# A change to a kernel

A Trainium2 kernel in raw Bass. Each change is traced through the code before it is run; then its result is given, and at the end why.

## The inputs

From the reference program:

~~~python
kernel_name = 'mk_pixart_seq_d2_seqx_r4_b3f794'
~~~

The reference program's inputs, by name, type and shape:

~~~text
x: float32 [2, 1024, 256]
cond_1024: float32 [2, 256]
ctx_1024: float32 [2, 154, 256]
L0_xcond_ln_gamma: float32 [256]
L0_xcond_ln_beta: float32 [256]
L0_xcond_Wq: float32 [256, 256]
L0_xcond_Wk: float32 [256, 256]
L0_xcond_Wv: float32 [256, 256]
L0_xcond_router_W: float32 [768, 3]
L0_xcond_router_b: float32 [3]
L0_xcond_e_w1: float32 [3, 768, 512]
L0_xcond_e_b1: float32 [3, 512]
L0_xcond_e_w2: float32 [3, 512, 256]
L0_xcond_e_b2: float32 [3, 256]
L0_xcond_gate_w1: float32 [768, 256]
L0_xcond_gate_b1: float32 [256]
L0_xcond_gate_w2: float32 [256, 256]
L0_xcond_gate_b2: float32 [256]
L0_xcond_out_w: float32 [256, 256]
L0_xcond_out_b: float32 [256]
L1_xcond_Wq: float32 [256, 256]
L1_xcond_bq: float32 [256]
L1_xcond_Wkv: float32 [256, 512]
L1_xcond_bkv: float32 [512]
L1_xcond_Wp: float32 [256, 256]
L1_xcond_bp: float32 [256]
L1_xcond_Wss_q: float32 [256, 512]
L1_xcond_bss_q: float32 [512]
L1_xcond_Wss_kv: float32 [256, 512]
L1_xcond_bss_kv: float32 [512]
~~~

## The kernel

This version passes the check below. Parts that the changes do not touch are left out, as marked.

~~~python
from contextlib import ExitStack
import concourse.bass as bass
from concourse import mybir
F32 = mybir.dt.float32
F32R = mybir.dt.float32r
ALU = mybir.AluOpType
ACT = mybir.ActivationFunctionType
AX = mybir.AxisListType
P = 128
BATCH, SEQ, D, CTX = 2, 1024, 256, 154
KC = D // P
TILE = 256
NSUB = TILE // P
TPB = SEQ // TILE
NT = BATCH * TPB
TAIL = CTX - P
EXPERTS, RH = 3, 512
ZCOLS = D + EXPERTS * RH
UCOLS = 256
NU = ZCOLS // UCOLS
HEADS, DH = 16, D // 16
PAIRS = HEADS // 2
GROUPS = HEADS // 4
STACK = 96
KROWS = STACK + 4
BROWS = STACK + 4
# ... lines 27 to 30 left out
ERING = 6
# ... lines 32 to 40 left out
C_ID, C_HEAD, C_ROW, C_PAIR, C_GROUP, C_SIGN, C_LOW, C_SEL = 0, 128, 130, 134, 136, 141, 142, 143
C_VEC = 151
BCOLS = 16
MROWS = STACK
# ... lines 45 to 47 left out
NCONST = C_RB + 4
def slot_heads():
    return [2 * (g + GROUPS * (i // 2)) + i % 2 for g in range(GROUPS) for i in range(4)]
def shape_constants(np):
# ... lines 52 to 58 left out
    c[STACK:KROWS, C_PAIR] = (1, 0, 1, 0)
    c[STACK:KROWS, C_PAIR + 1] = (0, 1, 0, 1)
# ... lines 61 to 63 left out
    c[STACK:BROWS, C_SIGN] = (-1, 1, 1, 1)
    for i in range(PAIRS):
        c[(i, 32 + i), C_SEL + i] = 1
    c[64:STACK, C_LOW] = 1
    c[STACK + 1, C_LOW] = 1
    return c
def packed(np, v):
# ... lines 71 to 82 left out
    contexts = np.zeros((BATCH, P, KC, 160), np.float32)
    tokens = np.zeros((P, BATCH, 2, D), np.float32)
    for b in range(BATCH):
# ... lines 86 to 108 left out
STEPS = {
# ... lines 110 to 137 left out
    "scalar": {
# ... lines 139 to 153 left out
        "route": ["pm", "pd"],
        "logit": ["ex"],
        "z": ["t"],
        "h": ["h"],
        "gate": ["g"],
        "xhat": ["xh"],
        "qx": ["x0", "x1"],
        "query": ["q0", "q1"],
        "row": ["h"],
        "score": ["e"],
        "raw": ["v"],
# ... lines 165 to 171 stand in the diff
        "vt": ["l"],
        "w2": ["l"],
        "cb": ["cb"],
        "silu": ["sc"],
        "group": ["b"],
        "mod": ["mod"],
        "bq": ["bq"],
        "keyn": ["var"],
        "key": ["k", "kh", "kl", "v", "vt"],
        "ln": ["var"],
        "att": ["t"],
# ... lines 183 to 201 left out
    "gpsimd": {
        "setup2": ["fill", "ones"],
# ... lines 204 to 214 left out
        "zero": ["h", "l0", "l1"],
# ... lines 216 to 283 left out
SETUP = {
# ... lines 285 to 290 left out
    "fill": (120.23, 120.27, 120.77, 120.82, 121.09, 121.76, 121.98, 127.05, 127.63, 128.86, 129.54, 129.71, 131.45, 131.47),
    "sel": 114.7, "unstack": 105, "bias2": (26.4, 26.7), "zero": 102.7,
# ... lines 293 to 295 left out
def schedule():
# ... lines 297 to 302 left out
    for name in ("setup", "load", "warm"):
# ... lines 304 to 321 left out
    for name in ("zero", "sel", "unstack"):
# ... lines 323 to 325 left out
    for i in range(FILLS):
        place(SETUP["fill"][i], ("fill", i))
    for t in range(NT):
# ... lines 329 to 349 left out
        for c in range(PAIRS):
# ... lines 351 to 375 left out
INSTANCE = {
# ... lines 377 to 381 left out
    "evac": lambda t, j: EXPERTS * t + j - 1, "most": lambda t, u: NSUB * PAIRS * t + u,
# ... lines 383 to 388 left out
def build(nc, a, out):
    with ExitStack() as ctx:
        def sem(name):
            return ctx.enter_context(nc.semaphore(name))
        def psum(name, shape):
            return ctx.enter_context(nc.psum_tensor(name, shape, F32))
        Z = psum("hidden_banks", [P, 2, 512])
# ... lines 396 to 402 left out
        def put(name, shape, dt=F32, offset=None):
            size = 4
            for n in shape[1:]:
                size *= n
            o = at[0] if offset is None else offset
            if offset is None:
                at[0] += (size + 31) // 32 * 32
            return nc.alloc_sbuf_tensor_at(name, shape, dt, offset=o)
# ... lines 411 to 418 left out
            return made + [start]
        CN = put("constants", [P, NCONST])
        ident = CN[:, C_ID:C_ID + P]
        GAM, BET, BQ0, BK = (CN[:, C_VEC + i:C_VEC + i + KC] for i in (V_GAMMA, V_BETA, V_BQ, V_BK))
        CO = CN[:, C_VEC + V_COND:C_VEC + V_COND + BATCH * KC].rearrange("p (b k) -> p k b", k=KC)
        B2T = CN[:, C_VEC + V_B2:C_VEC + V_B2 + EXPERTS * KC].rearrange("p (e k) -> p k e", k=KC)
        BSS = CN[:, C_VEC + V_BSS:C_VEC + V_BSS + 8]
        RW = CN[:, C_RW:C_RW + 18].rearrange("p (k e) -> p k e", e=EXPERTS)
        RB = CN[:, C_RB:C_RB + EXPERTS]
        weights_at = at[0]
        WNh = put("hidden_w_high", [P, KC, ZCOLS], F32R)
# ... lines 430 to 436 stand in the diff
        GWh = put("gate_out_high", [P, KC, D], F32R)
        GWl = put("gate_out_low", [P, KC, D], F32R)
        WQh = put("query_w_high", [P, KC, D], F32R)
        WQl = put("query_w_low", [P, KC, D], F32R)
        WPh = put("proj_w_high", [P, GROUPS, D], F32R)
        WPl = put("proj_w_low", [P, GROUPS, D], F32R)
        A = put("score_w", [P, BATCH, KC, CTX + EXPERTS])
# ... lines 444 to 450 stand in the diff
        BSEL = put("bias_rows", [P, 2 + EXPERTS], F32R)
        columns_at = at[0]
        B2G = put("second_bias_columns", [P, KC, P])
        COT = put("condition_silu", [P, KC, BATCH])
        MOD = put("modulation", [P, 8, BATCH])
        BQ = put("query_bias", [P, KC, BATCH])
        HALF = put("minus_half", [P, NSUB])
        ST0 = put("stats0", [P, NSUB, 6])
        MV0 = put("mean_var0", [P, NSUB, 2])
        RS0 = put("rstd0", [P, NSUB])
        ST1 = put("stats1", [P, NSUB, 6])
# ... lines 462 to 464 left out
        TC = put("condition_tanh", [P, KC, BATCH])
# ... lines 466 to 480 left out
        LT = [put(f"tail_rows{b}", [P, KC, 32]) for b in range(BATCH)]
# ... lines 482 to 485 left out
        keys1_at = keys_at + 4 * PAIRS * 2 * CTX
# ... lines 487 to 490 left out
        assert used1 <= keys1_at + 4 * PAIRS * 2 * CTX
# ... lines 492 to 503 left out
        PTh = put("probs_T_high", [P, 2, TILE], F32R)
        PTl = put("probs_T_low", [P, 2, TILE], F32R)
        PTD = put("probs_T_tail", [P, 2, TILE], F32R)
        EB = put("exps", [P, NSUB, CTX], offset=at[0])
        xhat_at = at[0]
        XH0 = put("x_hat0", [P, NSUB, D])
        NXf = put("normed", [P, KC, TILE])
        PB = put("probs", [P, NSUB, P + STACK])
        GWR, CBF, CBH, _ = run(hidden_at, [("gate_out_raw", [P, KC, D], F32), ("second_bias_full", [P, D], F32),
                                           ("second_bias_high", [P, D], F32R)])
        BR, BRH, BRL, _ = run(high_at, [("hidden_bias", [ZCOLS // BCOLS, BCOLS], F32), ("hidden_bias_high", [ZCOLS // BCOLS, BCOLS], F32R),
                                        ("hidden_bias_low", [ZCOLS // BCOLS, BCOLS], F32R)])
# ... lines 516 to 522 stand in the diff
            ("sums_spread", [P, GROUPS, TILE], F32), ("outs_high", [P, GROUPS, TILE], F32R),
            ("outs_low", [P, GROUPS, TILE], F32R)])
        SDL, AHL, ALL, _ = run(weights_at, [
            ("last_sums_spread", [P, GROUPS, TILE], F32), ("last_outs_high", [P, GROUPS, TILE], F32R),
            ("last_outs_low", [P, GROUPS, TILE], F32R)])
        DUP = put("outs_twice", [P, GROUPS, TILE], offset=outs_at - 4 * GROUPS * TILE)
        DUPL = put("last_outs_twice", [P, GROUPS, TILE], offset=weights_at + 2 * 4 * GROUPS * TILE)
        SDN, AHN, ALN, spare = run(weights_at + 4 * KC * ZCOLS, [
            ("next_sums_spread", [P, GROUPS, TILE], F32), ("next_outs_high", [P, GROUPS, TILE], F32R),
            ("next_outs_low", [P, GROUPS, TILE], F32R)])
        DUPN = put("next_outs_twice", [P, GROUPS, TILE], offset=spare - 4 * GROUPS * TILE)
        SUMF = put("last_sums_first", [P, TILE], offset=spare)
        assert spare + 4 * TILE <= weights_at + 2 * 4 * KC * ZCOLS
        QSL, RAWL, spare = run(experts_at, [
            ("last_query_stack", [STACK, PAIRS, TILE], F32R), ("last_outs_and_sums", [P, GROUPS, TILE], F32)])
# ... lines 538 to 541 left out
        NMS, SELT, SELB, after = run(weights_at + 2 * 4 * KC * ZCOLS + 4 * ZCOLS, [
            ("max_halves", [MROWS, 2, TILE], F32R), ("head_rows_of_tails", [MROWS, PAIRS // 2, P], F32R), ("head_rows", [MROWS, PAIRS], F32R)])
        assert after <= weights_at + 2 * 4 * KC * ZCOLS + 2 * 4 * ZCOLS
# ... lines 545 to 547 left out
        XH2, KX, K1, after = run(R1, [("x_hat2", [P, 2, D], F32), ("ctx_mod_T", [P, KC, 224], F32),
                                      ("keys1", [P, KC, KCOLS], F32)])
        keep = R1 + 3 * 4 * KC * TILE
        assert after <= keep
        KMH, KML, VTM, after = run(keep, [("keys1_high", [P, KC, 2, CTX], F32R), ("keys1_low", [P, KC, 2, CTX], F32R),
                                          ("tail_values", [P, D], F32)])
        assert after <= exps_at
        WPR = put("proj_w_raw", [P, GROUPS, D], offset=exps_at)
        at[0] = max(end1, end2)
        setup_at = at[0]
        CXL = put("context_tokens", [P, BATCH, 2, D])
        QL = put("queries_low", [P, KC, TILE], F32R, offset=at[0])
        WQR = put("query_w_raw", [P, KC, D])
        XH1, NMH, NML, _ = run(setup_at, [("x_hat1", [P, NSUB, D], F32), ("max_high", [HEADS, TILE], F32R),
# ... lines 562 to 570 stand in the diff
            steps_of[id(made)] = STEPS[engine][stage]
            return made
        (tensor_cv, tensor_ck, tensor_fold, tensor_vw, tensor_vt, tensor_w2, tensor_cb, tensor_mod, tensor_bq,
         tensor_keyx, tensor_key, tensor_bias2, tensor_norm, tensor_att, tensor_prob, tensor_logit, tensor_z,
         tensor_p, tensor_qx, tensor_query, tensor_most, tensor_row, tensor_score, tensor_value, tensor_proj,
         tensor_last) = (
            step_sem("tensor", s) for s in STEPS["tensor"])
        (scalar_cv, scalar_ck, scalar_fold, scalar_gsplit, scalar_unit, scalar_vw, scalar_vt, scalar_w2,
         scalar_silu, scalar_split, scalar_keyx, scalar_bias2, scalar_norm, scalar_low, scalar_att,
         scalar_route, scalar_logit, scalar_z, scalar_h, scalar_gate, scalar_xhat, scalar_qx, scalar_query,
         scalar_row, scalar_score, scalar_raw, scalar_out) = (
            step_sem("scalar", s) for s in STEPS["scalar"])
        (vector_setup, vector_bias1, vector_fold, vector_vw, vector_vt, vector_w2, vector_cb, vector_silu,
# ... lines 584 to 591 left out
        vector_results = sem("vector_results")
        gpsimd_part = sem("gpsimd_part")
        small_loaded = sem("small_loaded")
        fold_loaded = [sem(f"fold{u}_loaded") for u in range(1, NU)]
        gate_w_loaded = sem("gate_w_loaded")
        first_loaded = [sem(f"first{i}_loaded") for i in range(3)]
        bias_placed = sem("bias_placed")
        x_loaded = [sem(f"x_slot{i}_loaded") for i in range(SLOTS)]
        unit_loaded = [sem(f"unit_ring{i}_loaded") for i in range(URING)]
        hidden_bias_loaded = sem("hidden_bias_loaded")
        out_w_loaded = sem("out_w_loaded")
        broadcasts_loaded = sem("broadcasts_loaded")
        modulation_w_loaded = sem("modulation_w_loaded")
        kv_w_loaded = sem("kv_w_loaded")
        context_tokens_loaded = sem("context_tokens_loaded")
        value_b_loaded = sem("value_b_loaded")
        query_w_loaded = sem("query_w_loaded")
        proj_low_made = sem("proj_low_made")
        proj_w_loaded = sem("proj_w_loaded")
        again_loaded = [sem(f"again_ring{i}_loaded") for i in range(2)]
        keys_placed = [sem(f"keys{b}_placed") for b in range(BATCH)]
# ... lines 613 to 618 stand in the diff
                return INSTANCE[key[0]](*key[1:])
            return key[1]
        def upto(semaphore, key, step):
            names = steps_of[id(semaphore)]
            return instance(key) * len(names) + names.index(step) + 1
        ring_of = ring_users()
        class Count:
            n = 0
            def one(self):
                self.n += 1
                return 1
        for e in STEPS:
# ... lines 631 to 644 left out
        def raw(ap):
            return ap.bitcast(F32)
        def row_source(t, h):
            if t < LAST:
                return NMH[:, :], NML[:, :], HEADS
            return NMS[0:PAIRS, h, :], NMS[32:32 + PAIRS, h, :], PAIRS
# ... lines 651 to 660 left out
        def stack_of(t):
            return QSL if t == LAST else QS
# ... lines 663 to 676 left out
        def _(sp):
            def unit_load(u):
                if u >= URING:
                    sp.wait_ge(tensor_vw, upto(tensor_vw, ("vw", 0, u - URING), "m"))
                    sp.wait_ge(tensor_vt, upto(tensor_vt, ("vt", u - URING), "m"))
                    sp.wait_ge(gpsimd_unit, upto(gpsimd_unit, ("unit", u - URING), "l"))
                sp.dma_start(U[:, u % URING, :, :], a["units"][u]).then_inc(unit_loaded[u % URING], 16)
            def fold_load(u):
                sp.dma_start(W2T[:, u - 1, :, :], a["folds"][:, u - 1, :, :]).then_inc(fold_loaded[u - 1], 16)
            def load(key):
                sp.dma_start(FW0[:, :], a["first"][:, 0, :]).then_inc(first_loaded[0], 16)
                sp.dma_start(FW1[:, :], a["first"][:, 1, :]).then_inc(first_loaded[1], 16)
                sp.dma_start(CN[:, :], a["small"]).then_inc(small_loaded, 16)
                sp.dma_start(X[:, 0, :, :], tokens_of(a["x"], 0)).then_inc(x_loaded[0], 16)
# ... lines 691 to 696 stand in the diff
                        row = STACK + 2 + i
                        sp.dma_start(raw(VWD[row:row + 1, b, :]), raw(part[:, :])).then_inc(bias_placed, 16)
                unit_load(2)
                sp.dma_start(OW[:, :, :], a["out_w"]).then_inc(out_w_loaded, 16)
                sp.dma_start(GWR[:, :, :], a["gate_out"]).then_inc(gate_w_loaded, 16)
                sp.dma_start(CBF[0:32, :], a["gate_rows"]).then_inc(broadcasts_loaded, 16)
                sp.dma_start(OB[:, :], a["out_b"].partition_broadcast(P)).then_inc(broadcasts_loaded, 16)
                unit_load(3)
                fold_load(1)
                unit_load(4)
                fold_load(2)
# ... lines 708 to 721 left out
                        sp.wait_ge(tensor_vw, upto(tensor_vw, ("vw", 0, u), "m"))
                        sp.wait_ge(tensor_vt, upto(tensor_vt, ("vt", u), "m"))
                        sp.wait_ge(gpsimd_unit, upto(gpsimd_unit, ("unit", u), "l"))
                    sp.dma_start(WPR[:, :, :], a["proj_w"]).then_inc(proj_w_loaded, 16)
                    return
                sp.wait_ge(tensor_mod, upto(tensor_mod, ("mod", MODS - 1), "mod"))
                for t in range(2, SLOTS):
                    sp.dma_start(X[:, t, :, :], tokens_of(a["x"], t)).then_inc(x_loaded[t], 16)
            def pair_keys(key):
                b = key[1]
                sp.wait_ge(vector_key, upto(vector_key, key, "kl"))
# ... lines 733 to 740 stand in the diff
                                     raw(part[32 * r:32 * r + 32, :, :, :])).then_inc(keys_placed[b], 16)
            def stack(key):
                t, r = key[1:]
                sp.wait_ge(vector_query, upto(vector_query, ("query", t), "q1"))
                if t == LAST:
                    sp.wait_ge(tensor_p, upto(tensor_p, ("p", LAST, NU - 1), "p"))
                elif t:
                    sp.wait_ge(tensor_score, upto(tensor_score, ("score", t - 1, 3 * r + 2), "s"))
# ... lines 749 to 754 stand in the diff
            def row(key):
                t, h = key[1:]
                if t == LAST:
                    return
                sp.wait_ge(vector_row, upto(vector_row, key, "l"))
                high, low, rows = row_source(t, h)
                for j in range(2):
                    for i, part in enumerate((high, low)):
                        dst = STACK + 2 * i + j
                        sp.dma_start(raw(QS[dst:dst + 1, :, :]), raw(part[rows // 2 * j:rows // 2 * j + rows // 2, :])).then_inc(
                            maxima_placed, 16)
            def unstack(key):
                sp.wait_ge(gpsimd_zero, upto(gpsimd_zero, key, "l1"))
                for r in range(GROUPS):
                    rows = slice(32 * r, 32 * r + 32)
                    sp.dma_start(raw(LKH[rows, :, r, :]), raw(KS[1][0:32, 2 * r:2 * r + 2, :, :].rearrange("p f j n -> p f (j n)"))).then_inc(
                        last_keys_placed, 16)
                    for f in range(KC):
                        sp.dma_start(raw(LKL[f][rows, r, :]),
                                     raw(KS[1][64:STACK, 2 * r + f, :, :].rearrange("p j n -> p (j n)"))).then_inc(last_keys_placed, 16)
# ... lines 775 to 795 left out
            parts = {"load": load, "late": late, "stack": stack, "row": row, "proj": proj, "last": last, "reload": reload, "again": again, "key": pair_keys, "unstack": unstack}
# ... lines 797 to 800 left out
        def _(act):
            def setup(key):
# ... lines 803 to 806 left out
            def context_v(key):
                b = key[1]
                act.wait_ge(tensor_cv, upto(tensor_cv, key, "v"))
                act.wait_ge(vector_setup, upto(vector_setup, ("setup", 0), "fill"))
# ... lines 811 to 825 left out
                u = key[1]
                act.wait_ge(unit_loaded[u % URING], 16 * (u // URING + 1))
                nc.scalar.copy(WNh[:, :, unit_columns(u)], U[:, u % URING, 0:KC, :]).then_inc(scalar_unit, 1)
            def gate_split(key):
                act.wait_ge(gate_w_loaded, 16)
                nc.scalar.copy(GWh[:, :, :], GWR[:, :, :]).then_inc(scalar_gsplit, 1)
            def context_w(key):
                b, u = key[1:]
                act.wait_ge(tensor_vw, upto(tensor_vw, key, "m"))
                if b:
                    act.wait_ge(tensor_z, upto(tensor_z, ("z", AGAIN, u), "z"))
                nc.scalar.copy(VWh[:, unit_columns(u)], w_bank(b, u)).then_inc(scalar_vw, 1)
# ... lines 838 to 843 stand in the diff
                    nc.scalar.copy(VWD[0:32, b, unit_columns(u)], tail).then_inc(scalar_vt, 1)
                act.wait_ge(scalar_vt, upto(scalar_vt, key, "h1"))
                nc.scalar.copy(VWD[32:64, :, unit_columns(u)], raw(VWD[0:32, :, unit_columns(u)])).then_inc(scalar_vt, 1)
            def w2(key):
                u = key[1]
                act.wait_ge(tensor_w2, upto(tensor_w2, key, "m"))
                nc.scalar.mul(W2h[:, 2 * (u - 1):2 * u, :], halves(V0[:, :]), 0.25).then_inc(scalar_w2, 1)
            def split(key):
                high, full, loaded = ((WQh, WQR, query_w_loaded), (WPh, WPR, proj_w_loaded))[key[1]]
                act.wait_ge(loaded, 16)
                nc.scalar.copy(high[:, :, :], full[:, :, :]).then_inc(scalar_split, 1)
            def expert_bias(key):
                i = key[1]
                act.wait_ge(tensor_bias2, upto(tensor_bias2, key, "m"))
# ... lines 858 to 863 stand in the diff
            def keyx(key):
                b = key[1]
                act.wait_ge(tensor_keyx, upto(tensor_keyx, key, "t"))
                act.wait_ge(vector_mod, upto(vector_mod, ("mod", MODS - 1), "mod"))
                act.wait_ge(tensor_vt, upto(tensor_vt, ("vt", NU - 1), "m"))
                act.wait_ge(gpsimd_unit, upto(gpsimd_unit, ("unit", NU - 1), "l"))
                for m in range(KC):
                    nc.scalar.activation(KX[:, m, 0:CTX], S[:, 0, 160 * m:160 * m + CTX], ACT.Identity,
                                         scale=MOD[:, 4 + m, b:b + 1], bias=MOD[:, 6 + m, b:b + 1])
                    nc.scalar.activation(KX[:, m, CTX:CTX + TAIL], S[:, 0, 160 * m + P:160 * m + CTX], ACT.Identity,
                                         scale=MOD[:, 4 + m, b:b + 1], bias=MOD[:, 6 + m, b:b + 1]).then_inc(scalar_keyx, 1)
            def norm(key):
# ... lines 876 to 894 left out
            def route(key):
# ... lines 896 to 900 left out
                nc.scalar.copy(PTD[0:STACK, t % 2, :], H[0:STACK, TILE:2 * TILE]).then_inc(scalar_route, 1)
# ... lines 902 to 970 left out
            def score(key):
                t, w = key[1:]
                if w >= ERING:
                    act.wait_ge(tensor_value, upto(tensor_value, ("value", t, (w - ERING) // 3), "v"))
# ... lines 975 to 979 left out
                nc.scalar.activation(E[:, w % ERING, :], S[:, ring_of[key][0], :], ACT.Exp).then_inc(scalar_score, 1)
# ... lines 981 to 993 left out
            parts = {"setup": setup, "silu": silu, "cv": context_v, "ck": context_k, "fold": fold, "gsplit": gate_split, "unit": unit, "vw": context_w, "vt": context_tail,
# ... lines 995 to 1001 left out
        def _(dve):
# ... lines 1003 to 1007 left out
                dve.wait_ge(vector_results, results.n)
                for s, rows in chunks:
                    v.bn_aggr(mean_var[0:rows, s, :], stats[0:rows, s, :]).then_inc(vector_results, results.one())
                dve.wait_ge(vector_results, results.n)
                v.tensor_scalar(mean_var[:, :, 1], mean_var[:, :, 1], EPS, None, ALU.add).then_inc(own_sem, 1)
            tokens = [(s, P) for s in range(NSUB)]
            def split_low(dst, full, high):
                return v.tensor_tensor(dst, full, raw(high), ALU.subtract)
            def setup(key):
                v.memset(PB[:, :, :], 0.0).then_inc(vector_setup, 1)
                v.memset(HALF[:, :], -0.5)
# ... lines 1019 to 1024 stand in the diff
                dve.wait_ge(vector_results, results.n)
                split_low(BRL[:, :], BR[:, :], BRH[:, :]).then_inc(vector_bias1, 1)
            def silu(key):
                dve.wait_ge(scalar_silu, upto(scalar_silu, key, "tc"))
                v.scalar_tensor_tensor(out=COT[:, :, :], in0=TC[:, :, :], scalar=1.0, in1=CO[:, :, :],
                                       op0=ALU.add, op1=ALU.mult).then_inc(vector_silu, 1)
# ... lines 1031 to 1039 stand in the diff
                v.memset(B2G[:, :, 0:32], 0.0)
                v.tensor_copy(B2G[:, :, 32:P].rearrange("p k (e n) -> p k e n", e=EXPERTS),
                              B2T[:, :, :].unsqueeze(3).to_broadcast([P, KC, EXPERTS, 32])).then_inc(vector_group, 1)
            def mod(key):
                i = key[1]
                m = slice(2 * i, 2 * i + 2)
                dve.wait_ge(tensor_mod, upto(tensor_mod, key, "mod"))
                dve.wait_ge(vector_group, upto(vector_group, ("group", 0), "b"))
                v.scalar_tensor_tensor(out=MOD[:, m, :], in0=S[:, i % 2, 0:2 * BATCH].rearrange("p (m b) -> p m b", m=2),
                                       scalar=0.5, in1=BSS[:, m].unsqueeze(2).to_broadcast([P, 2, BATCH]),
                                       op0=ALU.mult, op1=ALU.add).then_inc(vector_mod, 1)
            def query_bias(key):
# ... lines 1052 to 1055 left out
                v.tensor_tensor(BQ[:, :, :], S[:, 1, 0:KC * BATCH].rearrange("p (f b) -> p f b", f=KC),
                                BQ0[:, :].unsqueeze(2).to_broadcast([P, KC, BATCH]), ALU.add).then_inc(vector_bq, 1)
            def fold(key):
                b = key[1]
                if b == 0:
                    dve.wait_ge(small_loaded, 16)
                    dve.wait_ge(vector_setup, upto(vector_setup, ("setup", 0), "fill"))
# ... lines 1063 to 1065 left out
                v.tensor_copy(VRF[0:STACK, 1, 0:EXPERTS], S[0:STACK, 0, 4:4 + EXPERTS]).then_inc(vector_results, results.one())
# ... lines 1067 to 1070 left out
                split_low(VRC[64:STACK, b, 1, 0:4], VRF[64:STACK, 1, :], VRC[64:STACK, b, 1, 0:4]).then_inc(vector_fold, 1)
# ... lines 1072 to 1076 left out
            def context_tail(key):
                u = key[1]
                rows = slice(STACK, STACK + 2)
                for b in range(BATCH):
                    tail, anchor = tail_bank(u)[32 * b:32 * b + 32, 0:UCOLS], tail_bank(u)[64 + 32 * b:66 + 32 * b, 0:UCOLS]
                    dve.wait_ge(scalar_vt, upto(scalar_vt, key, f"h{b}"))
                    v.tensor_tensor(VWD[64:STACK, b, unit_columns(u)], tail, raw(VWD[0:32, b, unit_columns(u)]), ALU.subtract)
                    last = v.scalar_tensor_tensor(out=VWD[rows, b, unit_columns(u)], in0=anchor, scalar=CN[rows, C_LOW:C_LOW + 1],
                                                  in1=raw(VWD[rows, b, unit_columns(u)]), op0=ALU.mult, op1=ALU.subtract)
# ... lines 1086 to 1091 left out
            def bias_out(key):
# ... lines 1093 to 1100 left out
                v.scalar_tensor_tensor(out=CB[:, :], in0=raw(CBH[:, :]), scalar=CN[:, C_HEAD:C_HEAD + 1], in1=CBF[:, :],
# ... lines 1102 to 1110 left out
            def pair_keys(key):
# ... lines 1112 to 1120 left out
                else:
                    dve.wait_ge(keys_placed[0], 16 * (3 * GROUPS + 1))
# ... lines 1123 to 1129 left out
                for f in range(KC):
                    for j in range(2):
                        last = v.tensor_scalar(KMH[:, f, j, :], K1[:, f, P * j:P * j + CTX], CN[:, C_HEAD + j:C_HEAD + j + 1],
# ... lines 1133 to 1135 left out
                for f in range(KC):
                    for j in range(2):
                        last = v.scalar_tensor_tensor(out=KML[:, f, j, :], in0=K1[:, f, P * j:P * j + CTX],
                                                      scalar=CN[:, C_HEAD + j:C_HEAD + j + 1],
# ... lines 1140 to 1146 left out
                for i in range(2):
                    last = v.tensor_scalar(VT[b][:, i::2, 0:DH], VTM[:, :].rearrange("p (h r) -> p h r", r=DH)[:, i::2, :],
                                           CN[:, C_ROW + i:C_ROW + i + 1], None, ALU.mult)
# ... lines 1150 to 1154 left out
            def att(key):
# ... lines 1156 to 1162 left out
                v.tensor_tensor(LG[:, :, :], bank[:, :, CTX:CTX + EXPERTS],
                                RC[:, b, :].unsqueeze(1).to_broadcast([P, NSUB, EXPERTS]), ALU.add).then_inc(vector_att, 1)
# ... lines 1165 to 1168 left out
            def route(key):
# ... lines 1170 to 1172 left out
                split_low(PTD[32:64, t % 2, :], H[32:64, TILE:2 * TILE], PTD[32:64, t % 2, :]).then_inc(vector_route, 1)
# ... lines 1174 to 1260 left out
            def most(key):
# ... lines 1262 to 1264 left out
                first, step = (c, PAIRS) if t < LAST else (8 * (c // 4) + c % 4, 4)
# ... lines 1266 to 1295 left out
            def outs_low(key):
# ... lines 1297 to 1300 left out
                v.scalar_tensor_tensor(out=both[:, g, :], in0=raw(high[:, g, :]), scalar=CN[:, C_HEAD + 1:C_HEAD + 2], in1=twice[:, g, :],
# ... lines 1302 to 1311 left out
            parts = {"setup": setup, "bias1": hidden_bias, "silu": silu, "group": groups, "fold": fold,
                     "vw": context_w, "vt": context_tail, "w2": w2, "cb": bias_out, "mod": mod, "bq": query_bias, "keyn": keyn, "key": pair_keys, "ln": ln,
# ... lines 1314 to 1320 left out
        def _(pool):
# ... lines 1322 to 1324 left out
            def setup_values(key):
                p = nc.gpsimd
                p.memset(MV2[:, :, :], 1.0)
                for b in range(BATCH):
# ... lines 1329 to 1333 left out
                for b in range(BATCH):
                    for g in range(GROUPS):
                        p.memset(VA[b][:, 4 * g:4 * g + 4, DH + 4 * g:DH + 4 * g + 4], 1.0)
                        last = p.tensor_copy(VT[b][:, 4 * g:4 * g + 4, DH + 4 * g:DH + 4 * g + 4],
                                             CN[:, C_ROW:C_ROW + 4].unsqueeze(2).to_broadcast([P, 4, 4]))
# ... lines 1339 to 1375 left out
            def select(key):
# ... lines 1377 to 1379 left out
                p.tensor_copy(SELB[:, :], CN[0:MROWS, C_SEL:C_SEL + PAIRS])
                for j in range(2):
                    first = C_SEL + PAIRS // 2 * j
                    last = p.tensor_copy(SELT[:, :, 64 * j:64 * j + 64],
                                         CN[0:MROWS, first:first + PAIRS // 2].unsqueeze(2).to_broadcast([MROWS, PAIRS // 2, 64]))
# ... lines 1385 to 1408 left out
            def prob(key):
# ... lines 1410 to 1413 left out
                else:
                    pool.wait_ge(vector_setup, upto(vector_setup, ("setup", 0), "fill"))
                scale = SM0[:, 2, :].unsqueeze(2)
                nc.gpsimd.tensor_tensor(PB[:, :, 0:P], EB[:, :, 0:P], scale.to_broadcast([P, NSUB, P]), ALU.mult)
                nc.gpsimd.tensor_tensor(PB[:, :, P:P + STACK].rearrange("p s (j n) -> p s j n", j=3)[:, :, :, 0:TAIL],
                                        EB[:, :, P:CTX].unsqueeze(2).to_broadcast([P, NSUB, 3, TAIL]),
                                        scale.unsqueeze(3).to_broadcast([P, NSUB, 3, TAIL]), ALU.mult).then_inc(gpsimd_prob, 1)
            def split(key):
# ... lines 1422 to 1428 left out
                nc.gpsimd.tensor_scalar(low_[:, :, :], full[:, :, :], CN[:, C_HEAD:C_HEAD + 1], None, ALU.mult).then_inc(gpsimd_split, 1)
# ... lines 1430 to 1443 left out
            parts = {"setup2": setup_values, "gsplit": gate_split, "unit": unit, "split": split, "keyn": keyn, "ln": ln, "norm": norm, "prob": prob,
                     "low": low, "h": hidden, "qn": qn, "zero": zeros, "sel": select, "sum": sums}
# ... lines 1446 to 1449 left out
        def _(pe):
            mm = nc.tensor.matmul
            def exact(out_, left, right, start, stop, skip=False):
                (lh, ll), (rh, rl) = left, right
                mm(out_, lh, rh, start=start, stop=False, skip_group_check=skip)
                mm(out_, ll, rh, start=False, stop=False, skip_group_check=skip)
                return mm(out_, lh, rl, start=False, stop=stop, skip_group_check=skip)
            def plain(out_, pairs):
                for i, (l, r) in enumerate(pairs):
                    last = mm(out_, l, r, start=(i == 0), stop=(i == len(pairs) - 1))
# ... lines 1460 to 1465 left out
            def warm_up(key):
                pe.wait_ge(vector_setup, upto(vector_setup, ("setup", 0), "zero"))
                for _ in range(WARM):
                    mm(halves(Z[:, 1, :])[:, :, 0:P], PB[:, 0, 0:P], PB[:, :, 0:P], start=True, stop=True)
# ... lines 1470 to 1480 left out
            def fold(key):
# ... lines 1482 to 1496 left out
                plain(S[:, 0, 8:8 + EXPERTS], [(CO[:, k, b:b + 1].to_broadcast([P, P]), RW[:, 2 * KC + k, :])
# ... lines 1498 to 1514 left out
            def context_tail(key):
# ... lines 1516 to 1522 left out
                for k in range(KC):
                    for b in range(BATCH):
                        mm(tail_bank(u)[32 * b:32 * b + 32, 0:UCOLS], LT[b][:, k, :], U[:, u % URING, KC + k, :],
                           start=(k == 0), stop=(k == KC - 1))
                    for b in range(BATCH):
                        last = mm(tail_bank(u)[64 + 32 * b:96 + 32 * b, 0:UCOLS], CO[:, k, b:b + 1].to_broadcast([P, 32]),
# ... lines 1529 to 1547 left out
            def mod(key):
# ... lines 1549 to 1557 left out
                for j in range(2):
                    m = 2 * (i % 2) + j
                    last = plain(S[:, i % 2, BATCH * j:BATCH * j + BATCH],
                                 [(WSS[:, w, k, P * m:P * m + P], COT[:, k, :]) for k in range(KC)])
                last.then_inc(tensor_mod, 1)
            def query_bias(key):
# ... lines 1564 to 1566 left out
                for f in range(KC):
                    last = plain(S[:, 1, BATCH * f:BATCH * f + BATCH],
                                 [(WQR[:, k, P * f:P * f + P], MOD[:, 2 + k, :]) for k in range(KC)])
                last.then_inc(tensor_bq, 1)
            def keyx(key):
# ... lines 1572 to 1576 left out
                for k in range(KC):
                    pe.transpose(S[:, 0, 160 * k:160 * k + P], XH2[:, 0, P * k:P * k + P], ident)
                    last = pe.transpose(S[:, 0, 160 * k + P:160 * k + CTX], XH2[0:TAIL, 1, P * k:P * k + P],
                                        CN[0:TAIL, C_ID:C_ID + TAIL])
                last.then_inc(tensor_keyx, 1)
            def pair_keys(key):
# ... lines 1583 to 1596 left out
            def expert_bias(key):
# ... lines 1598 to 1602 left out
                for j in range(2 - i):
                    e = 1 + 2 * i + j
                    last = mm(V0[:, D * j:D * j + D], BSEL[:, e:e + 1].to_broadcast([P, P]), CB[:, :], start=True, stop=True)
# ... lines 1606 to 1628 left out
            def prob(key):
                t = key[1]
                pe.wait_ge(gpsimd_prob, upto(gpsimd_prob, key, "p"))
                for s in range(NSUB):
                    pe.transpose(H[:, P * s:P * s + P], PB[:, s, 0:P], ident)
                    last = pe.transpose(H[0:STACK, TILE + P * s:TILE + P * s + P], PB[:, s, P:P + STACK], ident)
                last.then_inc(tensor_prob, 1)
            def logit(key):
                t = key[1]
                b = t // TPB
                pe.wait_ge(vector_route, upto(vector_route, ("route", t), "dl"))
                for s in range(NSUB):
                    c = slice(P * s, P * s + P)
                    mm(H[:, 8 * s:8 * s + 8], PTh[:, t % 2, c], VRC[:, b, 0, :], start=(s == 0), stop=False, skip_group_check=True)
                    mm(H[:, 8 * s:8 * s + 4], PTl[:, t % 2, c], VRC[:, b, 0, 0:4], start=False, stop=False, skip_group_check=True)
                    last = mm(H[:, 8 * s:8 * s + 4], PTD[0:STACK, t % 2, c], VRC[0:STACK, b, 1, 0:4], start=False, stop=True,
                              skip_group_check=True)
                last.then_inc(tensor_logit, 1)
            def hidden_half(t, u, i):
                c = slice(UCOLS * u + P * i, UCOLS * u + P * i + P)
                half = Z[:, hidden_bank(t, u), TILE * i:TILE * i + TILE]
                for m in range(KC):
# ... lines 1651 to 1657 stand in the diff
                if u == 0:
                    pe.wait_ge(gpsimd_low, upto(gpsimd_low, ("low", t), "n"))
                    pe.wait_ge(vector_route, upto(vector_route, ("route", t), "dl"))
                if t == 0:
                    pe.wait_ge(gpsimd_unit, upto(gpsimd_unit, ("unit", u), "l"))
                    pe.wait_ge(vector_vw, upto(vector_vw, ("vw", 0, u), "l"))
                    pe.wait_ge(vector_vt, upto(vector_vt, ("vt", u), "l"))
                    if u == 0:
                        pe.wait_ge(vector_group, upto(vector_group, ("group", 0), "b"))
                        pe.wait_ge(bias_placed, 16 * 2 * BATCH)
                elif t == AGAIN + 1:
# ... lines 1669 to 1677 left out
            def second(key):
# ... lines 1679 to 1695 left out
                for i in range(2):
                    wh, wl = (GWh[:, i, :], GWl[:, i, :]) if u == 0 else (W2h[:, 2 * (u - 1) + i, :], W2l[:, 2 * (u - 1) + i, :])
                    for s in range(NSUB):
# ... lines 1699 to 1702 left out
                        if u % 2 == 0 and i == 1 and (t < PLAIN or u == 0):
                            last = mm(bank, BSEL[:, j:j + 1].to_broadcast([P, P]), CB[:, :], start=False, stop=True, skip_group_check=True)
# ... lines 1705 to 1742 left out
            def most(key):
# ... lines 1744 to 1752 left out
                if u == 0 and t % TPB == 0:
                    pe.wait_ge(keys_placed[b], 16 * (3 * GROUPS + 1))
# ... lines 1755 to 1761 left out
                else:
                    mm(bank, QS[0:STACK, c, P * s:P * s + P],
                       KS[b][0:STACK, c, :, :].rearrange("p j n -> p (j n)"), start=True, stop=True).then_inc(tensor_most, 1)
            def row(key):
                t, h = key[1:]
                rows = row_source(t, h)[2]
                pe.wait_ge(vector_most, upto(vector_most, ("most", t, NSUB * PAIRS * (h + 1) // parts_of(t) - 1), "s"))
                ring_free(key)
                for s in range(NSUB):
                    last = pe.transpose(S[0:rows, ring_of[key][0], P * s:P * s + P], MX[:, s, rows * h:rows * h + rows], ident)
                last.then_inc(tensor_row, 1)
            def score(key):
                t, w = key[1:]
                b = t // TPB
                g, i = divmod(w, 3)
                if t == LAST:
                    if w % (SCORES // 2) == 0:
                        pe.wait_ge(vector_row, upto(vector_row, ("row", LAST, w // (SCORES // 2)), "l"))
                    if i == 0:
# ... lines 1781 to 1786 stand in the diff
                    k0 = (P * j + 2 * TAIL * j) if i < 2 else LAST_TAIL
                    left = KS[b][:, c, :, :].rearrange("p j n -> p (j n)")[:, k0:k0 + P]
                    bank = S[:, ring_of[key][0], TILE * j:TILE * j + TILE]
                    if t < LAST:
                        last = mm(bank, left, QS[:, c, :], start=True, stop=True)
                        continue
                    mm(bank, left[0:STACK, :], QSL[:, c, :], start=True, stop=False)
                    k = c % 4 + 4 * j
                    maxima = SELB[:, k:k + 1].to_broadcast([MROWS, P]) if i < 2 else SELT[:, c % 4, :]
                    last = mm(bank, maxima, NMS[:, g // 2, :], start=False, stop=True)
                last.then_inc(tensor_score, 1)
            def value(key):
# ... lines 1799 to 1811 left out
                for i in range(4):
                    mm(V0[32 * i:32 * i + 32, TILE * (g % 2):TILE * (g % 2) + TILE], VA[b][:, 4 * g + i, :],
                       E[:, (w + i // 2) % ERING, TILE * (i % 2):TILE * (i % 2) + TILE], start=True, stop=False)
                for i in range(4):
                    last = mm(V0[32 * i:32 * i + 32, TILE * (g % 2):TILE * (g % 2) + TILE], VT[b][:, 4 * g + i, :],
                              E[:, (w + 2) % ERING, TILE * (i // 2):TILE * (i // 2) + TILE], start=False, stop=True)
                last.then_inc(tensor_value, 1)
            def proj_part(t, s, groups):
                both = out_tiles(t)[2]
                c = slice(P * s, P * s + P)
                for g in groups:
                    mm(proj_bank(t, s), both[:, g, c], WPh[:, g, :], start=(g == 0), stop=False)
                    last = mm(proj_bank(t, s), both[:, g, c], WPl[:, g, :], start=False, stop=(g == GROUPS - 1))
                    if g == 0:
                        mm(proj_bank(t, s), BSEL[:, 1 + EXPERTS:2 + EXPERTS].to_broadcast([P, P]), CB[:, :], start=False, stop=False)
# ... lines 1827 to 1848 left out
            def fill(key):
                if key[1] == 0:
                    pe.wait_ge(vector_evac, upto(vector_evac, ("evac", LAST, EXPERTS), "o"))
                for _ in range(4):
                    mm(O[:, 0:TILE], WPh[:, 0, 0:P], WPh[:, 0, :], start=True, stop=True)
            parts = {"warm": warm_up, "fill": fill, "cv": context_v, "ck": context_k, "fold": fold, "vw": context_w, "vt": context_tail, "w2": w2, "cb": bias_out, "mod": mod, "bq": query_bias,
                     "keyx": keyx, "key": pair_keys, "bias2": expert_bias, "norm": norm, "att": att, "prob": prob, "logit": logit,
# ... lines 1856 to 1860 left out
def kernel(**inputs):
# ... lines 1862 to 1869 left out
    out = nc.dram_tensor("out", (BATCH, SEQ, D), F32, kind="ExternalOutput").ap()
# ... lines 1871 to 1873 left out
~~~

## The check

Each version is built for the chip and then run in the instruction-level simulator with its race detector on. The run must end, and the outputs must be finite and agree with the reference within bounds. A version can fail by a data race, a semaphore race, a deadlock, NaN or inf, wrong values, a read of memory that it has not written, or a refusal by the build. The simulator fills memory that was never written with NaN and refuses most reads of bytes that still belong to an earlier tile.

## Change 1, to the kernel above

~~~diff
--- before.py
+++ after.py
@@ -165,7 +165,7 @@
         "out": ["h"],
     },
     "vector": {
-        "setup": ["zero", "fill"],
+        "setup": ["zero", "fill", "pad"],
         "bias1": ["b"],
         "fold": ["VR", "RC"],
         "vw": ["l"],
@@ -430,7 +430,7 @@
         WNl = put("hidden_w_low", [P, KC, ZCOLS], F32R)
         VWh = put("context_w_high", [P, ZCOLS], F32R)
         VWl = put("context_w_low", [P, ZCOLS], F32R)
-        VWD = put("context_w_tail", [BROWS, BATCH, ZCOLS], F32R)
+        VWD = put("context_w_tail", [P, BATCH, ZCOLS], F32R)
         experts_at = at[0]
         W2h = put("expert_out_high", [P, 2 * (NU - 1), D], F32R)
         W2l = put("expert_out_low", [P, 2 * (NU - 1), D], F32R)
@@ -444,7 +444,7 @@
         VRC = put("router_context", [P, BATCH, 2, 8], F32R)
         RC = put("router_const", [P, BATCH, EXPERTS])
         keys_at = at[0]
-        KS = [put(f"pair_keys{b}", [KROWS, PAIRS, 2, CTX], F32R) for b in range(BATCH)]
+        KS = [put(f"pair_keys{b}", [P, PAIRS, 2, CTX], F32R) for b in range(BATCH)]
         VA = [put(f"head_values{b}", [P, HEADS, 2 * DH]) for b in range(BATCH)]
         VT = [put(f"head_values_tail{b}", [P, HEADS, 2 * DH]) for b in range(BATCH)]
         CB = put("second_bias", [P, D], F32R)
@@ -516,7 +516,7 @@
         R1 = at[0]
         QH, XQh, XQl, QS, E, RAW, SUM, end1 = run(R1, [
             ("queries_high", [P, KC, TILE], F32R), ("query_in_high", [P, KC, TILE], F32R), ("query_in_low", [P, KC, TILE], F32R),
-            ("query_stack", [KROWS, PAIRS, TILE], F32R), ("exp_ring", [P, ERING, 512], F32),
+            ("query_stack", [P, PAIRS, TILE], F32R), ("exp_ring", [P, ERING, 512], F32),
             ("outs_and_sums", [P, GROUPS, TILE], F32), ("sums", [P, TILE], F32)])
         exps_at = R1 + 3 * 4 * KC * TILE + 4 * PAIRS * TILE
         SD, AH, AL, outs_at = run(exps_at, [
@@ -562,9 +562,10 @@
                                           ("max_low", [HEADS, TILE], F32R)])
         bias_at = at[0]
         BV = put("value_bias_row", [P, D])
-        PP = put("pair_rows", [KROWS, 2, CTX], F32R)
+        PP = put("pair_rows", [P, 2, CTX], F32R)
         BX = put("expert_bias", [P, 2, D], offset=bias_at)
         BX3 = put("expert_bias3", [P, D], offset=columns_at)
+        PP_ZEROS = PP[KROWS:P, :, :].rearrange("p j n -> p (j n)")[:, 0:TILE]
         steps_of = {}
         def step_sem(engine, stage):
             made = sem(f"{engine}_{stage}")
@@ -613,6 +614,7 @@
         pair_placed = [sem(f"query_pairs{r}_placed") for r in range(GROUPS)]
         maxima_placed = sem("maxima_placed")
         last_keys_placed = sem("last_keys_placed")
+        queries_padded = sem("queries_padded")
         stored = sem("stored")
         def instance(key):
             if key[0] in INSTANCE:
@@ -691,6 +693,7 @@
                 sp.dma_start(SCW2[:, :, :], a["query_score_w"]).then_inc(first_loaded[2], 16)
                 unit_load(0)
                 unit_load(1)
+                sp.wait_ge(vector_setup, upto(vector_setup, ("setup", 0), "pad"))
                 sp.wait_ge(vector_bias1, upto(vector_bias1, ("bias1", 0), "b"))
                 for i, part in enumerate((BRH, BRL)):
                     for b in range(BATCH):
@@ -733,8 +736,8 @@
                 sp.wait_ge(vector_group, upto(vector_group, ("group", 0), "b"))
                 if b:
                     sp.wait_ge(tensor_w2, upto(tensor_w2, ("w2", NU - 1), "m"))
-                sp.dma_start(raw(KS[b][STACK:KROWS, :, :, :]),
-                             raw(PP[STACK:KROWS, :, :]).unsqueeze(1).to_broadcast([KROWS - STACK, PAIRS, 2, CTX])).then_inc(keys_placed[b], 16)
+                sp.dma_start(raw(KS[b][STACK:P, :, :, :]),
+                             raw(PP[STACK:P, :, :]).unsqueeze(1).to_broadcast([P - STACK, PAIRS, 2, CTX])).then_inc(keys_placed[b], 16)
                 for r in range(GROUPS):
                     for j, part in enumerate((KMH, KMH, KML)):
                         sp.dma_start(raw(KS[b][32 * j:32 * j + 32, 2 * r:2 * r + 2, :, :]),
@@ -749,6 +752,9 @@
                 else:
                     sp.wait_ge(keys_placed[1], 16 * (3 * GROUPS + 1))
                     sp.wait_ge(vector_key, upto(vector_key, ("key", 1), "vt"))
+                if t == 0 and r == 0:
+                    sp.dma_start(raw(QS[KROWS:P, :, :]), raw(PP_ZEROS).unsqueeze(1).to_broadcast([P - KROWS, PAIRS, TILE])).then_inc(
+                        queries_padded, 16)
                 for j, part in enumerate((QH, QL, QH)):
                     sp.dma_start(raw(stack_of(t)[32 * j:32 * j + 32, 2 * r:2 * r + 2, :]),
                                  raw(part[32 * r:32 * r + 32, :, :])).then_inc(pair_placed[r], 16)
@@ -838,6 +844,8 @@
             def context_tail(key):
                 u = key[1]
                 act.wait_ge(tensor_vt, upto(tensor_vt, key, "m"))
+                if u == 0:
+                    act.wait_ge(vector_setup, upto(vector_setup, ("setup", 0), "pad"))
                 for b in range(BATCH):
                     tail, anchor = tail_bank(u)[32 * b:32 * b + 32, 0:UCOLS], tail_bank(u)[64 + 32 * b:66 + 32 * b, 0:UCOLS]
                     nc.scalar.copy(VWD[STACK:STACK + 2, b, unit_columns(u)], anchor)
@@ -858,6 +866,7 @@
                 if i:
                     nc.scalar.copy(BX3[:, :], V0[:, 0:D]).then_inc(scalar_bias2, 1)
                     return
+                act.wait_ge(queries_padded, 16)
                 act.wait_ge(keys_placed[1], 16 * (3 * GROUPS + 1))
                 act.wait_ge(vector_key, upto(vector_key, ("key", 1), "vt"))
                 nc.scalar.copy(BX[:, :, :], halves(V0[:, :])).then_inc(scalar_bias2, 1)
@@ -1019,6 +1028,7 @@
                 for b in range(BATCH):
                     v.memset(LT[b][:, :, :], 0.0)
                 v.memset(VRF[:, :, :], 0.0).then_inc(vector_setup, 1)
+                v.memset(raw(VWD[STACK:P, :, :]), 0.0).then_inc(vector_setup, 1)
             def hidden_bias(key):
                 dve.wait_ge(hidden_bias_loaded, 16)
                 v.tensor_copy(BRH[:, :], BR[:, :]).then_inc(vector_results, results.one())
@@ -1031,9 +1041,9 @@
             def groups(key):
                 dve.wait_ge(small_loaded, 16)
                 dve.wait_ge(vector_setup, upto(vector_setup, ("setup", 0), "fill"))
-                v.tensor_copy(PTD[STACK:BROWS, :, :], CN[STACK:BROWS, C_SIGN:C_SIGN + 1].unsqueeze(2).to_broadcast([BROWS - STACK, 2, TILE]))
+                v.tensor_copy(PTD[STACK:P, :, :], CN[STACK:P, C_SIGN:C_SIGN + 1].unsqueeze(2).to_broadcast([P - STACK, 2, TILE]))
                 for j in range(2):
-                    v.tensor_copy(PP[STACK:KROWS, j, :], CN[STACK:KROWS, C_PAIR + j:C_PAIR + j + 1].to_broadcast([KROWS - STACK, CTX]))
+                    v.tensor_copy(PP[STACK:P, j, :], CN[STACK:P, C_PAIR + j:C_PAIR + j + 1].to_broadcast([P - STACK, CTX]))
                 scales = BSS[:, :].rearrange("p (w i m) -> p w i m", w=2, i=2)[:, :, 0, :]
                 v.tensor_scalar(scales, scales, 1.0, None, ALU.add)
                 v.tensor_copy(BSEL[:, :], CN[:, C_GROUP:C_GROUP + 2 + EXPERTS])
@@ -1651,7 +1661,7 @@
                     exact(half, (WNh[:, m, c], WNl[:, m, c]), (NXh[:, t % 2, m, :], NXl[:, t % 2, m, :]), m == 0, False)
                 b = t // TPB
                 exact(half, (VWh[:, c], VWl[:, c]), (PTh[:, t % 2, :], PTl[:, t % 2, :]), False, False)
-                return mm(half, VWD[0:BROWS, b, c], PTD[0:BROWS, t % 2, :], start=False, stop=True)
+                return mm(half, VWD[:, b, c], PTD[:, t % 2, :], start=False, stop=True)
             def hidden_first(key):
                 t, u = key[1:]
                 g = NU * t + u
@@ -1781,6 +1791,8 @@
                         pe.wait_ge(pair_placed[g], 16 * 3 * (t + 1))
                 elif w == 0:
                     pe.wait_ge(maxima_placed, 16 * 4 * (t + 1))
+                    if t == 0:
+                        pe.wait_ge(queries_padded, 16)
                 ring_free(key)
                 for j in range(2):
                     c = 2 * g + (i if i < 2 else j)
~~~

### Trace

1. Hunks in order.
- `STEPS["vector"]["setup"]` gains a third step "pad" (`vector_setup`).
- `VWD` grows from 100 to 128 partitions.
- `KS[b]` grows from 100 to 128 partitions.
- `QS` grows from 100 to 128 partitions.
- `PP` grows to 128 partitions; new view `PP_ZEROS` = `PP[100:128]`, first 256 of 308 columns.
- New semaphore `queries_padded`.
- SP `load`: waits for "pad" before the bias-row DMAs into `VWD`.
- SP `pair_keys`: broadcast DMA `PP[96:128]` into `KS[b][96:128]`.
- SP `stack` (0,0): new DMA `PP_ZEROS` into `QS[100:128]`, +16 on `queries_padded`.
- ACT `context_tail`: waits for "pad" at u = 0.
- ACT `expert_bias` i = 0: waits for `queries_padded` >= 16.
- DVE `setup`: `v.memset(raw(VWD[STACK:P, :, :]), 0.0)`, +1 on `vector_setup`.
- DVE `groups`: `PTD` and `PP` copies widen to rows 96:128.
- PE `hidden_half`: last matmul contracts 128 rows of `VWD` and `PTD`.
- PE `score`: waits for `queries_padded` at t = 0, w = 0.

2. `vector_setup` counts. The increments are the `PB` memset (1), the `VRF` memset (2) and the new `VWD` memset (3). With instance 0, `upto` gives 1 for "zero", 2 for "fill", 3 for "pad". The old waits keep their values and 3 is reached once.

3. Space. `put` forms `size` from `shape[1:]` only, so a larger partition count moves no offset. Could rows 100:128 of these byte ranges belong to another live tensor? Every SBUF tensor is allocated by column offset, so only aliases of the same range matter; they are taken in steps 4, 6, 7 and 8.

4. `VWD` writers of rows 96:128. The memset covers 96:128 for both batches and all 1792 columns. Later writers are the SP DMAs to `row = STACK + 2 + i` (98, 99) and ACT `nc.scalar.copy(VWD[STACK:STACK + 2, b, unit_columns(u)], anchor)` (96, 97). SP waits `vector_setup` >= 3 before its DMAs. ACT waits >= 3 at u = 0, and u = 1 to 6 follow that wait on the same queue. DVE `context_tail` reads and writes rows 96:98 after `dve.wait_ge(scalar_vt, ...)`, which follows the ACT wait. Both waiting streams depend on DVE `setup`, whose printed lines hold no wait, so no cycle forms. `VWD` ends at `experts_at`; `NMS`, `SELT`, `SELB` start at `weights_at + 2*4*KC*ZCOLS + 4*ZCOLS`, which is `VWl`, and the assert bounds them below `VWD`. No printed alias lands on it.

5. Is the memset legal? Start partition 96 with 32 partitions is one whole quadrant. The destination goes through `raw`, so float32 zeros land in a float32r tile that a float32r matmul then reads. The printed DMAs already fill `VWD`, `KS` and `QS` through `raw`, but a DMA is not a DVE write; whether the build demands a float32r writer from a compute engine, the Trainium skill does not say. Zero is exact in either format. This stays open as a build risk. The DVE neighbours, the `VRF` memset before and the `BRH` copy after, touch other bytes.

6. `groups`. `PTD[96:128]` takes `CN[96:128, C_SIGN]`; the printed constant is `c[STACK:BROWS, C_SIGN] = (-1, 1, 1, 1)`. `PP[96:128, j]` takes `C_PAIR + j`, printed only for rows 96:100. `CN` is loaded whole, `[P, NCONST]`, under `small_loaded`, so rows 100:128 are written. Lines 52 to 63 are left out; whether they set rows 100:128 of columns 134, 135, 141 is not printed. The other writers of `PTD` stop at row 96 (`PTD[0:STACK, t % 2, :]`, `PTD[32:64, ...]`). `vector_group` is raised on the last instruction of `groups`; the Trainium skill, "PSUM — Partial Sum Buffer", states that the VectorE queue is strict FIFO, and the widened copies sit in the positions of the old ones.

7. Hidden matmul. Rows 0:100 are as before. Rows 100:128 give `VWD` zero times a finite `PTD` constant, so the sum is unchanged. Order at t = 0: PE waits `vector_vt` (DVE, after the memset), and at u = 0 `vector_group` and `bias_placed` >= 64. Both new row ranges are written before the first read.

8. `KS[b][96:128]`. Still one DMA, so `keys_placed[b]` totals 16 * (1 + 12) = 208 = `16 * (3 * GROUPS + 1)`. The SP line `sp.wait_ge(vector_group, ...)` precedes it, closing the read of `PP`. The byte range is that of the old DMA, whose neighbours fill rows 0:96 under the same waits, including `tensor_w2` for b = 1. Setup aliases of that range are therefore retired on all their rows by those waits. The pool `zero` step is left out.

9. New `QS` DMA, source. `PP[100:128]` is `[28, 2, 154]`, contiguous 308, cut to 256, broadcast to `[28, 8, 256]`, equal to `QS[100:128, :, :]`. The Trainium skill, "DMA: Bandwidth & Descriptors", allows a repeated source and warns that only the full 16 means landed; both waits use 16 and there is one increment. The `PP` write is ordered by the earlier `vector_group` wait on SP. `BX` at `bias_at` is 2048 bytes, covering `BV` (1024) and the first 1024 bytes of `PP`, exactly the bytes `PP_ZEROS` reads. Does `nc.scalar.copy(BX...)` overwrite them early? `act.wait_ge(queries_padded, 16)` stands before it.

10. Does that wait deadlock? The DMA sits behind `sp.wait_ge(vector_query, ("query", 0) "q1")`, which needs tile 0's query, and that passes through ACT. So ACT must reach its ("query", 0) work before ("bias2", 0), or ACT stops on a DMA that needs ACT. `SETUP` places "bias2" at (26.4, 26.7); the time of ("query", 0) is in left-out lines. A printed hint: `QL` aliases `WQR`, and `BX` already waits for `keys_placed[1]` and ("key", 1) "vt", the same two waits as `stack` at t = 0, so both lie after the key stage. `BX` is expert bias for j = 1 and 2, and `second` adds that bias by matmul only when `t < PLAIN or u == 0`, so `BX` serves later tiles. The relative order is not printed.

11. New `QS` DMA, destination. `QS` starts at R1 + 3*2048 = `keep`, where `KMH`, `KML` (2464 bytes each) and `VTM` (1024) lie, 5952 of 8192 bytes. Their last readers are the key DMAs and the `VT` writes. The t = 0 branch waits `keys_placed[1]` >= 208 and "vt" directly above the new DMA; `keys_placed[0]` was awaited by DVE before batch 1's keys were written. Rows 100:128 are disjoint from `stack` (0:96) and `row` (96 to 99).

12. Score. For t = 0 to 6, `left` = `KS[b][:, c]` and `QS[:, c, :]` now both have 128 rows; extra rows multiply `PP[100:128]` values by `PP_ZEROS`, zero when those constant rows are zero. PE waits `queries_padded` at (0, 0); `keys_placed[b]` is awaited in `most`. Do rows 100:128 of `QS` survive? `SD`, `AH`, `AL` start at `exps_at` = `keep` + 8192, and `DUP` at `outs_at` − 4096 lies inside that run, past `QS`. For t = 7, `left[0:STACK, :]` with `QSL` is unchanged.

13. Weighing. No printed line yields a race, an unwritten read or a miscount. Open possibilities, in order met: a build refusal of the `raw` memset (step 5), a hang from the schedule order (step 10), wrong values from nonzero constant rows (step 6); none follows from printed code. The riskiest new access is the `PP_ZEROS` read against the `BX` write, closed by `act.wait_ge(queries_padded, 16)`. The forecast is a pass.

Verdict before the run: it passes the check (chance of passing: 62 in 100).

### Result

The version passed the check. It also gave the right result on a Trainium2 chip.

## Why change 1 passed

A near version read memory that it had not written, or went out of bounds:

~~~text
RuntimeError: Attempt to read data for sbuf tensor query_stack_133 (id: 90) accessed memory that's potentially conflicting with
  - keys1_high_164 (line 410, 
~~~

From that version to this one:

~~~diff
--- before.py
+++ after.py
@@ -566,4 +566,5 @@
         BX = put("expert_bias", [P, 2, D], offset=bias_at)
         BX3 = put("expert_bias3", [P, D], offset=columns_at)
+        PP_ZEROS = PP[KROWS:P, :, :].rearrange("p j n -> p (j n)")[:, 0:TILE]
         steps_of = {}
         def step_sem(engine, stage):
@@ -614,4 +615,5 @@
         maxima_placed = sem("maxima_placed")
         last_keys_placed = sem("last_keys_placed")
+        queries_padded = sem("queries_padded")
         stored = sem("stored")
         def instance(key):
@@ -751,4 +753,7 @@
                     sp.wait_ge(keys_placed[1], 16 * (3 * GROUPS + 1))
                     sp.wait_ge(vector_key, upto(vector_key, ("key", 1), "vt"))
+                if t == 0 and r == 0:
+                    sp.dma_start(raw(QS[KROWS:P, :, :]), raw(PP_ZEROS).unsqueeze(1).to_broadcast([P - KROWS, PAIRS, TILE])).then_inc(
+                        queries_padded, 16)
                 for j, part in enumerate((QH, QL, QH)):
                     sp.dma_start(raw(stack_of(t)[32 * j:32 * j + 32, 2 * r:2 * r + 2, :]),
@@ -862,4 +867,5 @@
                     nc.scalar.copy(BX3[:, :], V0[:, 0:D]).then_inc(scalar_bias2, 1)
                     return
+                act.wait_ge(queries_padded, 16)
                 act.wait_ge(keys_placed[1], 16 * (3 * GROUPS + 1))
                 act.wait_ge(vector_key, upto(vector_key, ("key", 1), "vt"))
@@ -1786,4 +1792,6 @@
                 elif w == 0:
                     pe.wait_ge(maxima_placed, 16 * 4 * (t + 1))
+                    if t == 0:
+                        pe.wait_ge(queries_padded, 16)
                 ring_free(key)
                 for j in range(2):
~~~

The weakest place is `QS`, now 128 partitions. For `t < LAST`, `mm(bank, left, QS[:, c, :], start=True, stop=True)` reads every partition of it, so the shape change alone adds rows 100:128 to the read. `stack` writes rows 0:96 and `row` writes 96 to 99.

`QS` starts at `R1 + 3 * 4 * KC * TILE`, which is `keep`, where `KMH` ("keys1_high") begins. Without a new writer, rows 100:128 of the first 2464 bytes still belong to that tensor. The near version's message names this pair, `query_stack_133` against `keys1_high_164`; the part shown names no instruction, and the `score` matmul is the only printed read of rows 100:128. The rule is the checker's: most reads of bytes that still belong to an earlier tile are refused. The earlier 100-row `QS` never reached those rows.

The DMA `sp.dma_start(raw(QS[KROWS:P, :, :]), raw(PP_ZEROS)...)` supplies the writer. It stands below the waits for `keys_placed[1]` at 208 and "vt", so the key tiles are retired first. `pe.wait_ge(queries_padded, 16)` orders the read. `act.wait_ge(queries_padded, 16)` holds back the `BX` copy: `BX` spans 2048 bytes from `bias_at`, covering `BV` and the first 1024 bytes of `PP`, which are the source columns. No run is shown that drops either wait alone, and no chip run of the near version is shown.

The trace in hindsight. Steps 9, 11 and 12 decided it: the alias of `QS` on `KMH`, the new DMA and its waits. Two small statements are false. Step 3 points to steps 4, 6, 7 and 8 for the aliases, but those of `PP` and `QS` are taken in steps 9, 11 and 12. Step 6 calls lines 52 to 63 left out, though lines 59 and 60, the `C_PAIR` constants, are printed. Step 13 ranked the `BX` write riskiest; the near run failed on the `QS` rows. Steps 6, 10 and 12 rested on left-out lines, and so did step 8's retiring of setup aliases and step 11's batch 0 wait. The pass settles that the build accepts the `raw` memset (step 5), that the ACT wait does not hang (step 10), and that constant rows 100:128 add nothing beyond the bounds (steps 6, 12).

To carry over. When a tile that aliases an earlier tensor gains partitions, find every read that slices it with `[:]` and check that the new rows get a writer under the new name. That writer must come after the old tensor's last reader and be ordered before the first read.
